# A change to a kernel

A Trainium2 kernel in raw Bass. Each change is traced through the code before it is run; then its result is given, and at the end why.

## The inputs

From the reference program:

~~~python
kernel_name = 'mk_perceiver_d4_seqx_r4_d57b8e'
~~~

The reference program's inputs, by name, type and shape:

~~~text
x: float32 [1, 128, 256]
ctx_1024: float32 [1, 12544, 256]
fside_SxS2_0: float32 [128, 12544]
fside_BxS2_0: float32 [1, 12544]
mask_BxS2_ik0: int32 [1, 12544]
mask_Bx1x1xS2_fk0: float32 [1, 1, 1, 12544]
L0_xattn_q_w: float32 [256, 256]
L0_xattn_q_b: float32 [256]
L0_xattn_k_w: float32 [256, 256]
L0_xattn_k_b: float32 [256]
L0_xattn_v_w: float32 [256, 256]
L0_xattn_v_b: float32 [256]
L0_attn_Wq: float32 [256, 256]
L0_attn_bq: float32 [256]
L0_attn_Wk: float32 [256, 256]
L0_attn_bk: float32 [256]
L0_attn_Wv: float32 [256, 256]
L0_attn_bv: float32 [256]
L0_ffn_Wg: float32 [256, 16]
L0_ffn_bg: float32 [16]
L0_ffn_w1: float32 [16, 256, 256]
L0_ffn_b1: float32 [16, 1]
L0_ffn_w2: float32 [16, 256, 256]
L0_ffn_b2: float32 [16, 1]
L0_ffn_w3: float32 [16, 256, 256]
L0_ffn_b3: float32 [16, 1]
L1_xattn_Wk: float32 [256, 256]
L1_xattn_bk: float32 [256]
L1_xattn_Wv: float32 [256, 256]
L1_xattn_bv: float32 [256]
L1_xattn_Wq: float32 [256, 256]
L1_xattn_bq: float32 [256]
L1_xattn_Wo: float32 [256, 256]
L1_xattn_bo: float32 [256]
L1_attn_Wq: float32 [256, 256]
L1_attn_Wk: float32 [256, 256]
L1_attn_Wv: float32 [256, 256]
L1_attn_Wb: float32 [256, 4]
L1_attn_conv_q_w: float32 [256, 4]
L1_attn_conv_k_w: float32 [256, 4]
L1_attn_conv_v_w: float32 [256, 4]
L1_attn_ms_w3: float32 [256, 3]
L1_attn_ms_w15: float32 [256, 15]
L1_attn_ms_w31: float32 [256, 31]
L1_attn_kernel_mix_w: float32 [192, 64]
L1_attn_channel_mixer_w: float32 [256, 256]
L1_attn_fusion_w1: float32 [268, 512]
L1_attn_fusion_b1: float32 [512]
L1_attn_fusion_w2: float32 [512, 12]
L1_attn_fusion_b2: float32 [12]
L1_attn_o_norm_w: float32 [64]
L1_attn_Wo: float32 [256, 256]
L1_ffn_gate_w: float32 [256, 8]
L1_ffn_w1: float32 [8, 256, 512]
L1_ffn_b1: float32 [8, 512]
L1_ffn_ln1_g: float32 [8, 512]
L1_ffn_ln1_b: float32 [8, 512]
L1_ffn_w2: float32 [8, 512, 256]
L1_ffn_b2: float32 [8, 256]
L1_ffn_ln_g: float32 [256]
L1_ffn_ln_b: float32 [256]
L2_xattn_wq: float32 [256, 256]
L2_xattn_bq: float32 [256]
L2_xattn_wk: float32 [256, 256]
L2_xattn_bk: float32 [256]
L2_xattn_wv: float32 [256, 256]
L2_xattn_bv: float32 [256]
L2_xattn_wo: float32 [256, 256]
L2_xattn_bo: float32 [256]
L2_attn_W: float32 [256, 768]
L2_ffn_w1: float32 [256, 1024]
L2_ffn_b1: float32 [1024]
L2_ffn_w2: float32 [1024, 256]
L2_ffn_b2: float32 [256]
L3_xattn_Wq: float32 [256, 256]
L3_xattn_bq: float32 [256]
L3_xattn_Wk: float32 [256, 256]
L3_xattn_bk: float32 [256]
L3_xattn_Wv: float32 [256, 256]
L3_xattn_bv: float32 [256]
L3_xattn_Wo: float32 [256, 256]
L3_xattn_bo: float32 [256]
L3_attn_ln_w: float32 [256]
L3_attn_ln_b: float32 [256]
L3_attn_w_qkv: float32 [768, 256]
L3_attn_w_out: float32 [256, 256]
L3_ffn_centroids: float32 [8, 256]
L3_ffn_ln_g: float32 [8, 256]
L3_ffn_ln_b: float32 [8, 256]
L3_ffn_w1: float32 [8, 1024, 256]
L3_ffn_b1: float32 [8, 1024]
L3_ffn_w2: float32 [8, 256, 1024]
L3_ffn_b2: float32 [8, 256]
~~~

## The kernel

This version passes the check below. Parts that the changes do not touch are left out, as marked.

~~~python
from contextlib import ExitStack
import numpy as np
import concourse.bass as bass
from concourse import mybir
F32 = mybir.dt.float32
I32 = mybir.dt.int32
F32R = mybir.dt.float32r
ALU = mybir.AluOpType
ACT = mybir.ActivationFunctionType
AX = mybir.AxisListType.X
P = 128
D = 256
DC = D // P
NKEYS = 12544
HX = 16
HD = D // HX
HPC = P // HD
BIG = 1e30
class Module:
    def __init__(self, nc, name):
        self.nc, self.name, self.stack, self.sems = nc, name, ExitStack(), {}
    def sb(self, name, shape, dtype=F32):
        return self.stack.enter_context(self.nc.sbuf_tensor(f"{self.name}_{name}", shape, dtype))
    def ps(self, name, shape=(P, 512), dtype=F32):
        return self.stack.enter_context(self.nc.psum_tensor(f"{self.name}_{name}", list(shape), dtype))
    def sem(self, name):
        if name not in self.sems:
            self.sems[name] = self.nc.alloc_semaphore(f"{self.name}_{name}")
        return self.sems[name]
    def end(self):
        self.nc.clear_and_free_semaphores(list(self.sems.values()))
        self.nc.all_engine_barrier()
        self.stack.close()
KB = 512
NBLK = NKEYS // KB
# ... lines 36 to 43 stand in the diff
    m = Module(nc, name)
    sb, ps, sem = m.sb, m.ps, m.sem
    x, ident = st["x"], st["ident"]
    has_wo = "wo" in w
    xn = sb("xn", [P, D])
    stats = sb("stats", [P, 6])
    mean_var = sb("mean_var", [P, 2])
    rstd = sb("rstd", [P, 2])
    xnT = sb("xnT", [P, DC, P])
    wq, wk, wv = (sb(n, [P, DC, D]) for n in ("wq", "wk", "wv"))
    wo = sb("wo", [P, DC, D]) if has_wo else None
    bias_q, bias_k = sb("bias_q", [P, DC]), sb("bias_k", [P, DC])
    bias_v = sb("bias_v", [P, D])
    bias_o = sb("bias_o", [P, D]) if has_wo else None
    qT = sb("qT", [P, DC, P])
    wk_part, wv_part = sb("wk_part", [P, 2, DC, D], F32R), sb("wv_part", [P, 2, DC, D], F32R)
    q_head = sb("q_head", [P, 2, HX, P], F32R)
    ctx = sb("ctx", [P, 2, DC, KB])
    ctx_part = sb("ctx_part", [P, 2, 2, DC, KB], F32R)
    kT = sb("kT", [P, 2, 2, DC, KB], F32R)
    v = sb("v", [P, 2, KB // P, HX, VW])
    raw = sb("raw", [P, 2, KB], I32 if mask_kind == "int" else F32) if mask_kind else None
    pad = sb("pad", [P, 2, KB]) if mask_kind == "two" else None
    mask = sb("mask", [P, 2, KB]) if mask_kind else None
    block_max = sb("block_max", [P, HX])
    neg_max = sb("neg_max", [P, 2, HX])
    max_step = sb("max_step", [P, HX])
    alpha = sb("alpha", [P, HX])
    prob = sb("prob", [P, P_RING, KB])
    probT = sb("probT", [P, PT_RING, KB])
    oT = sb("oT", [P, 4, P])
    acc = sb("acc", [P, HX, VW])
    rsum = sb("rsum", [P, HX])
    o = sb("o", [P, D])
    o2T = sb("o2T", [P, DC, P])
    p_s = [ps(f"p_s{i}") for i in range(S_RING)]
    p_t = [ps(f"p_t{i}") for i in range(T_RING)]
    p_proj, p_oT = ps("p_proj"), ps("p_oT")
    HIGH, LOW = 0, 1
    PRODUCTS = ((HIGH, HIGH), (LOW, HIGH), (HIGH, LOW))
    LAST = NBLK
    keys = lambda b: TAIL if isinstance(b, int) and b == LAST else KB
    def loads(b, odd):
# ... lines 87 to 92 stand in the diff
        with eng.Fori(1, NBLK // 2) as pair:
            body(pair * 2, 0)
            body(pair * 2 + 1, 1)
        body(LAST, LAST % 2)
    def copied(h):
        return "probT_copied_dve" if h % 4 in DVE_COPIES else "probT_copied_act"
    def copies(b, h):
        mine = [i for i in range(HX) if copied(i) == copied(h)]
        return b * len(mine) + len([i for i in mine if i <= h]) if h >= 0 else \
            b * len(mine) - len([i for i in mine if i - HX > h])
    def copy_turned(e, copy, b, odd, h):
        nk = keys(b)
        e.wait_ge(sem("turned"), b * HX + h + 1)
        if not (isinstance(b, int) and b == 0 and h < PT_RING):
            e.wait_ge(sem("valued"), b * 4 + h // 4 - 1)
        copy(probT[:, h % PT_RING, 0:nk], p_t[h % T_RING][:, 0:nk]).then_inc(sem(copied(h)), 1)
    with nc.Block() as block:
        @block.sync
        def _(e):
            e.dma_start(wq[:], w["wq"].rearrange("(c p) n -> p c n", p=P)).then_inc(sem("q_weights"), 16)
            e.dma_start(bias_q[:], w["bq"]).then_inc(sem("q_weights"), 16)
            e.dma_start(wk[:], w["wk"].rearrange("(c p) n -> p c n", p=P)).then_inc(sem("kv_weights"), 16)
            e.dma_start(bias_k[:], w["bk"]).then_inc(sem("kv_weights"), 16)
            e.dma_start(wv[:], w["wv"].rearrange("(c p) n -> p c n", p=P)).then_inc(sem("kv_weights"), 16)
            e.dma_start(bias_v[:], w["bv"]).then_inc(sem("out_weights"), 16)
            if has_wo:
                e.dma_start(wo[:], w["wo"].rearrange("(c p) n -> p c n", p=P)).then_inc(sem("out_weights"), 16)
                e.dma_start(bias_o[:], w["bo"]).then_inc(sem("out_weights"), 16)
            ctx_dram = w["ctxT"].rearrange("(c p) n -> p c n", p=P)
            def load(b, odd):
                nk = keys(b)
                late = not (isinstance(b, int) and b < 2)
                if late:
                    e.wait_ge(sem("ctx_split"), b - 1)
                e.dma_start(ctx[:, odd, :, 0:nk], ctx_dram[:, :, bass.ds(b * KB, nk)]).then_inc(sem(f"ctx_loaded_{odd}"), 16)
                if mask_kind:
                    if late:
                        e.wait_ge(sem("mask_made"), b - 1)
                    src = w["mask"]
                    if mask_kind == "two":
                        e.dma_start(raw[:, odd, 0:nk], src[:, bass.ds(b * KB, nk)]).then_inc(sem(f"mask_loaded_{odd}"), 16)
                        e.dma_start(pad[:, odd, 0:nk], w["pad"][:, bass.ds(b * KB, nk)].broadcast_to([P, nk])).then_inc(sem(f"mask_loaded_{odd}"), 16)
                    else:
                        e.dma_start(raw[:, odd, 0:nk], src[:, bass.ds(b * KB, nk)].broadcast_to([P, nk])).then_inc(sem(f"mask_loaded_{odd}"), 16)
            over_blocks(e, load)
        @block.gpsimd
        def _(e):
            e.memset(v[:], 0.0).then_inc(sem("v_zero"), 1)
            e.wait_ge(sem("v_zero"), 1)
            e.memset(v[:, :, :, :, HD:HD + 1], 1.0).then_inc(sem("v_ones"), 1)
            def split_ctx(b, odd):
# ... lines 144 to 150 stand in the diff
                e.tensor_tensor(low, ctx[:, odd, :, 0:nk], high.bitcast(F32), ALU.subtract).then_inc(sem("ctx_split"), 1)
            def make_mask(b, odd):
                nk = keys(b)
                e.wait_ge(sem(f"mask_loaded_{odd}"), loads(b, odd) * (32 if mask_kind == "two" else 16))
                if not (isinstance(b, int) and b < 2):
                    used = in_register(e, (b - 1) * HX)
                    e.wait_ge(sem("v_ones"), 1)
                    e.wait_ge(sem("maxed"), used)
                r, q = raw[:, odd, 0:nk], mask[:, odd, 0:nk]
                if mask_kind == "int":
                    i = e.tensor_scalar(q, r, 0.0, -BIG, ALU.is_gt, ALU.mult)
                elif mask_kind == "float":
                    i = e.tensor_scalar(q, r, -1e9, None, ALU.mult)
                else:
                    i = e.tensor_tensor(q, r, pad[:, odd, 0:nk], ALU.add)
                i.then_inc(sem("mask_made"), 1)
            def body(b, odd):
                if not (isinstance(b, int) and b == LAST):
                    split_ctx(b + 1, 1 - odd)
                if mask_kind:
                    make_mask(b, odd)
            split_ctx(0, 0)
            over_blocks(e, body)
        @block.tensor
        def _(e):
            e.wait_ge(sem("normed"), 1)
            for c in range(DC):
                i = e.transpose(p_t[0][:, c * P:(c + 1) * P], xn[:, c * P:(c + 1) * P], ident[:])
            i.then_inc(sem("xn_turned"), 1)
            def project(b, odd, part):
                nk = keys(b)
                if part == 0:
# ... lines 183 to 189 stand in the diff
                if part < 2:
                    for (wp, cp), c, start, stop in steps:
                        i = e.matmul(p_proj[:, 0:nk], wk_part[:, wp, c, part * P:(part + 1) * P],
                                     ctx_part[:, odd, cp, c, 0:nk], start=start, stop=stop)
                if part >= 2:
                    for t in range(2):
                        k0 = ((part - 2) * 2 + t) * P
                        if k0 < nk:
                            for (wp, cp), c, start, stop in steps:
                                i = e.matmul(p_proj[:, t * D:(t + 1) * D], ctx_part[:, odd, cp, c, k0:k0 + P],
                                             wv_part[:, wp, c, :], start=start, stop=stop)
                i.then_inc(sem("projected"), 1)
            def scores(b, odd, h):
                nk = keys(b)
                if not (isinstance(b, int) and b == 0 and h < S_RING):
                    e.wait_ge(sem("exped"), b * HX + h - S_RING + 1)
                for qp, kp in PRODUCTS:
                    i = e.matmul(p_s[h % S_RING][:, 0:nk], q_head[:, qp, h, :], kT[:, odd, kp, h // HPC, 0:nk],
                                 start=(qp, kp) == PRODUCTS[0], stop=(qp, kp) == PRODUCTS[-1])
                i.then_inc(sem("scored"), 1)
            def turn(b, odd, h):
                nk = keys(b)
                e.wait_ge(sem("exped"), b * HX + h + 1)
                if not (isinstance(b, int) and b == 0 and h < T_RING):
                    e.wait_ge(sem(copied(h - T_RING)), copies(b, h - T_RING))
                for t in range(nk // P):
                    i = e.transpose(p_t[h % T_RING][:, t * P:(t + 1) * P], prob[:, h % P_RING, t * P:(t + 1) * P], ident[:])
# ... lines 217 to 222 stand in the diff
                    if s in (max(DVE_COPIES), 3):
                        e.wait_ge(sem(copied(4 * g + s)), copies(b, 4 * g + s))
                for t in range(nk // P):
                    for s in range(4):
                        h = 4 * g + s
                        i = e.matmul(p_oT[VW * s:VW * s + VW, g * P:(g + 1) * P], v[:, odd, t, h, :],
                                     probT[:, h % PT_RING, t * P:(t + 1) * P], start=t == 0, stop=t == nk // P - 1)
                i.then_inc(sem("valued"), 1)
            def turn_out(b, projected):
                e.wait_ge(sem("oT_copied"), b + 1)
                e.wait_ge(sem("proj_copied"), projected)
                if not (isinstance(b, int) and b == 0):
                    e.wait_ge(sem("added"), b)
# ... lines 236 to 261 stand in the diff
                for c in range(DC):
                    i = e.matmul(p_t[1][:, oc * P:(oc + 1) * P], wq[:, c, oc * P:(oc + 1) * P], xnT[:, c, :],
                                 start=c == 0, stop=c == DC - 1)
            i.then_inc(sem("q_made"), 1)
            e.wait_ge(sem("kv_split"), 2)
            for part in range(4):
# ... lines 268 to 278 stand in the diff
                    i = e.transpose(p_t[0][:, c * P:(c + 1) * P], o[:, c * P:(c + 1) * P], ident[:])
                i.then_inc(sem("o2_turned"), 1)
                e.wait_ge(sem("o2T_copied"), 1)
                e.wait_ge(sem("out_weights"), 48)
                for c in range(DC):
                    i = e.matmul(p_proj[:, 0:D], o2T[:, c, :], wo[:, c, :], start=c == 0, stop=c == DC - 1)
                i.then_inc(sem("out_made"), 1)
        @block.scalar
        def _(e):
            e.wait_ge(sem("stats"), 2)
            e.activation(rstd[:, 0:1], rstd[:, 1:2], ACT.Sqrt).then_inc(sem("root"), 1)
            def copy_proj(b, odd, part):
                nk = keys(b)
                e.wait_ge(sem("projected"), b * 4 + part + 1)
                if part < 2:
                    e.activation(kT[:, odd, HIGH, part, 0:nk], p_proj[:, 0:nk], ACT.Identity,
                                 bias=bias_k[:, part:part + 1]).then_inc(sem("k_high"), 1)
                    return
                else:
                    t0 = (part - 2) * 2
                    nt = min(2, max(nk // P - t0, 0))
                    if nt:
                        i = e.activation(v[:, odd, t0:t0 + nt, :, 0:HD],
                                         p_proj[:, 0:nt * D].rearrange("p (t h d) -> p t h d", t=nt, h=HX), ACT.Copy)
                    else:
                        i = e.nop()
                i.then_inc(sem("proj_copied"), 1)
            def body(b, odd):
                first, last = isinstance(b, int) and b == 0, isinstance(b, int) and b == LAST
                nk = keys(b)
                for h in range(HX):
                    e.wait_ge(sem("maxed"), b * HX + h + 1)
                    if not (first and h < P_RING):
                        e.wait_ge(sem("turned"), b * HX + h - P_RING + 1)
                    e.activation(prob[:, h % P_RING, 0:nk], p_s[h % S_RING][:, 0:nk], ACT.Exp,
# ... lines 314 to 327 stand in the diff
            e.wait_ge(sem("kv_weights"), 48)
            e.copy(wk_part[:, HIGH], wk[:]).then_inc(sem("w_high"), 1)
            e.copy(wv_part[:, HIGH], wv[:]).then_inc(sem("w_high"), 1)
# ... lines 331 to 339 stand in the diff
            e.memset(acc[:], 0.0).then_inc(sem("acc_zero"), 1)
            e.memset(neg_max[:], BIG).then_inc(sem("acc_zero"), 1)
            e.wait_ge(sem("bn"), 1)
            e.bn_aggr(mean_var[:], stats[:]).then_inc(sem("stats"), 1)
            e.wait_ge(sem("stats"), 1)
            e.tensor_scalar(rstd[:, 1:2], mean_var[:, 1:2], 1e-5, None, ALU.add).then_inc(sem("stats"), 1)
            e.wait_ge(sem("root"), 1)
            e.reciprocal(rstd[:, 1:2], rstd[:, 0:1]).then_inc(sem("bn"), 1)
            e.wait_ge(sem("bn"), 2)
            e.tensor_scalar(xn[:], x[:], mean_var[:, 0:1], rstd[:, 1:2], ALU.subtract, ALU.mult).then_inc(sem("normed"), 1)
            e.wait_ge(sem("xn_turned"), 1)
            e.tensor_copy(xnT[:].rearrange("p c n -> p (c n)"), p_t[0][:, 0:D]).then_inc(sem("xnT_copied"), 1)
            def k_low(b, odd, part):
                nk = keys(b)
                e.wait_ge(sem("k_high"), b * 2 + part + 1)
                e.scalar_tensor_tensor(kT[:, odd, LOW, part, 0:nk], p_proj[:, 0:nk], bias_k[:, part:part + 1],
                                       kT[:, odd, HIGH, part, 0:nk].bitcast(F32), ALU.add,
                                       ALU.subtract).then_inc(sem("proj_copied"), 1)
            e.wait_ge(sem("q_made"), 1)
            e.wait_ge(sem("q_weights"), 32)
            for c in range(DC):
                e.tensor_scalar(qT[:, c, :], p_t[1][:, c * P:(c + 1) * P], bias_q[:, c:c + 1], float(HD) ** -0.5,
                                ALU.add, ALU.mult).then_inc(sem("q_copied"), 1)
            e.wait_ge(sem("q_copied"), DC)
            for h in range(HX):
                row = st["head_rows"][:, h % HPC:h % HPC + 1]
                e.tensor_scalar(q_head[:, HIGH, h, :], qT[:, h // HPC, :], row, None, ALU.mult).then_inc(sem("q_high"), 1)
            e.wait_ge(sem("kv_weights"), 48)
            e.wait_ge(sem("w_high"), 2)
            for full, part in ((wk, wk_part), (wv, wv_part)):
                e.tensor_tensor(part[:, LOW], full[:], part[:, HIGH].bitcast(F32), ALU.subtract).then_inc(sem("kv_split"), 1)
            e.wait_ge(sem("q_high"), HX)
            for h in range(HX):
                row = st["head_rows"][:, h % HPC:h % HPC + 1]
                e.scalar_tensor_tensor(q_head[:, LOW, h, :], qT[:, h // HPC, :], row,
                                       q_head[:, HIGH, h, :].bitcast(F32), ALU.mult, ALU.subtract).then_inc(sem("q_split"), 1)
            for part in range(2):
                k_low(0, 0, part)
            e.wait_ge(sem("acc_zero"), 2)
            def body(b, odd):
                first, last = isinstance(b, int) and b == 0, isinstance(b, int) and b == LAST
                nk = keys(b)
                if mask_kind:
                    e.wait_ge(sem("mask_made"), b + 1)
                for h in range(HX):
                    made = in_register(e, b * HX + h + 1)
                    if mask_kind:
                        e.wait_ge(sem("acc_zero"), 2)
                    e.wait_ge(sem("scored"), made)
                    s = p_s[h % S_RING][:, 0:nk]
                    if mask_kind:
                        e.tensor_tensor_reduce(s, s, mask[:, odd, 0:nk], 1.0, -3e38, ALU.add, ALU.max,
                                               block_max[:, h:h + 1]).then_inc(sem("head_maxed"), 1)
                    else:
                        e.tensor_reduce(block_max[:, h:h + 1], s, AX, ALU.max).then_inc(sem("head_maxed"), 1)
# ... lines 395 to 416 stand in the diff
                    e.wait_ge(sem("o_turned"), b)
                e.tensor_copy(oT[:].rearrange("p g n -> p (g n)"), p_oT[:]).then_inc(sem("oT_copied"), 1)
            def accumulate(b):
                e.wait_ge(sem("alpha"), b + 1)
                if not (isinstance(b, int) and b == 0):
                    e.wait_ge(sem("added"), b)
                a = acc[:, :, 0:HD + 1]
                e.tensor_tensor(a, a, alpha[:].unsqueeze(2).broadcast_to([P, HX, HD + 1]), ALU.mult).then_inc(sem("scaled"), 1)
                e.wait_ge(sem("scaled"), b + 1)
# ... lines 426 to 436 stand in the diff
            e.tensor_tensor(o[:].rearrange("p (h d) -> p h d", h=HX), acc[:, :, 0:HD],
                            rsum[:].unsqueeze(2).broadcast_to([P, HX, HD]), ALU.mult).then_inc(sem("rsum"), 1)
            e.wait_ge(sem("rsum"), 2)
            e.wait_ge(sem("out_weights"), 48 if has_wo else 16)
            e.tensor_tensor(o[:], o[:], bias_v[:], ALU.add).then_inc(sem("o_final"), 1)
            e.wait_ge(sem("o_final"), 1)
            if has_wo:
                e.wait_ge(sem("o2_turned"), 1)
                e.tensor_copy(o2T[:].rearrange("p c n -> p (c n)"), p_t[0][:, 0:D]).then_inc(sem("o2T_copied"), 1)
                e.tensor_tensor(x[:], x[:], bias_o[:], ALU.add).then_inc(sem("x_biased"), 1)
                e.wait_ge(sem("x_biased"), 1)
                e.wait_ge(sem("out_made"), 1)
                e.tensor_tensor(x[:], x[:], p_proj[:, 0:D], ALU.add)
            else:
                e.tensor_tensor(x[:], x[:], o[:], ALU.add)
    m.end()
def chain(e, sem):
    count = [0]
    def link(i):
        count[0] += 1
        i.then_inc(sem, 1)
        e.wait_ge(sem, count[0])
    return link
def norm_scratch(m, tag):
    return m.sb(f"{tag}_stats", [P, 6]), m.sb(f"{tag}_mean_var", [P, 2]), m.sb(f"{tag}_rstd", [P, 2])
def norm_vector(e, m, link, tag, scratch, src, out, eps=1e-5):
    stats, mean_var, rstd = scratch
    link(e.bn_stats(stats[:], src))
    link(e.bn_aggr(mean_var[:], stats[:]))
    e.tensor_scalar(rstd[:, 1:2], mean_var[:, 1:2], eps, None, ALU.add).then_inc(m.sem(f"{tag}_var"), 1)
    e.wait_ge(m.sem(f"{tag}_root"), 1)
    link(e.reciprocal(rstd[:, 1:2], rstd[:, 0:1]))
    e.tensor_scalar(out, src, mean_var[:, 0:1], rstd[:, 1:2], ALU.subtract, ALU.mult).then_inc(m.sem(f"{tag}_normed"), 1)
def norm_scalar(e, m, tag, scratch):
    rstd = scratch[2]
    e.wait_ge(m.sem(f"{tag}_var"), 1)
    e.activation(rstd[:, 0:1], rstd[:, 1:2], ACT.Sqrt).then_inc(m.sem(f"{tag}_root"), 1)
def turn_chunks(e, ident, bank, src, chunks=DC):
    for c in range(chunks):
        i = e.transpose(bank[:, c * P:(c + 1) * P], src[:, c * P:(c + 1) * P], ident[:])
    return i
def project_turned(e, bank, w, xT, chunks_out=DC, at=0):
    for oc in range(chunks_out):
        for c in range(DC):
            i = e.matmul(bank[:, at + oc * P:at + (oc + 1) * P], w[:, c, oc * P:(oc + 1) * P], xT[:, c, :],
                         start=c == 0, stop=c == DC - 1)
    return i
def project_rows(e, out, xT, w, chunks=DC):
    for c in range(chunks):
        i = e.matmul(out, xT[:, c, :], w[:, c, :], start=c == 0, stop=c == chunks - 1)
    return i
def chunked(w):
    return w.rearrange("(c p) n -> p c n", p=P)
def one_head_attention(nc, st, name, w, kind):
    m = Module(nc, name)
    sb, ps, sem = m.sb, m.ps, m.sem
    x, ident = st["x"], st["ident"]
    columns = kind == "columns"
    scale = float(D) ** -0.5
    scratch = norm_scratch(m, "ln")
    xn, xnT = sb("xn", [P, D]), sb("xnT", [P, DC, P])
    wq, wk, wv = (sb(n, [P, DC, D]) for n in ("wq", "wk", "wv"))
    bq, bk, bv = (sb("bq", [P, DC]), sb("bk", [P, DC]), sb("bv", [P, D])) if columns else (None, None, None)
    mask = sb("mask", [P, P])
    qT, kT, v = sb("qT", [P, DC, P]), sb("kT", [P, DC, P]), sb("v", [P, D])
    s, zero = sb("s", [P, P]), sb("zero", [P, P])
    top, low, total, inv = (sb(n, [P, 1]) for n in ("top", "low", "total", "inv"))
    prob, probT = sb("prob", [P, P]), sb("probT", [P, P])
    p_x, p_q, p_k, p_v, p_s, p_t, p_o = (ps(n) for n in ("p_x", "p_q", "p_k", "p_v", "p_s", "p_t", "p_o"))
    loads = [(wq, chunked(w["wq"])), (wk, chunked(w["wk"])), (wv, chunked(w["wv"])), (mask, w["mask"])]
    if columns:
        loads += [(bq, w["bq"]), (bk, w["bk"]), (bv, w["bv"])]
    with nc.Block() as block:
        @block.sync
        def _(e):
            for t, src in loads:
                e.dma_start(t[:], src).then_inc(sem("weights"), 16)
        @block.tensor
        def _(e):
            e.wait_ge(sem("ln_normed"), 1)
# ... lines 517 to 539 left out
        def _(e):
# ... lines 541 to 543 left out
            for c in range(DC):
                part = p_k[:, c * P:(c + 1) * P]
                i = e.activation(kT[:, c, :], part, ACT.Identity, bias=bk[:, c:c + 1]) if columns else \
                    e.copy(kT[:, c, :], part)
            i.then_inc(sem("k_copied"), 1)
            if not columns:
                e.wait_ge(sem("v_made"), 1)
                e.copy(v[:], p_v[:, 0:D]).then_inc(sem("v_copied"), 1)
# ... lines 552 to 554 left out
        def _(e):
# ... lines 556 to 561 left out
            for c in range(DC):
                part = p_q[:, c * P:(c + 1) * P]
                i = e.tensor_scalar(qT[:, c, :], part, bq[:, c:c + 1], scale, ALU.add, ALU.mult) if columns else \
                    e.tensor_scalar(qT[:, c, :], part, scale, None, ALU.mult)
# ... lines 566 to 592 left out
    sb, ps, sem = m.sb, m.ps, m.sem
# ... lines 594 to 701 left out
def top_two_experts(nc, st, name, w):
    m = Module(nc, name)
    sb, ps, sem = m.sb, m.ps, m.sem
# ... lines 705 to 727 left out
    with nc.Block() as block:
# ... lines 729 to 780 left out
        def _(e):
# ... lines 782 to 784 left out
            for x_ in range(E):
                e.wait_ge(sem("h_made"), x_ + 1)
                e.copy(h[:, x_], p_h[x_ % 2][:]).then_inc(sem("h_copied"), 1)
# ... lines 788 to 852 left out
LEAD = max(TAPS) - 1
def delta_rule_attention(nc, st, name, w):
    m = Module(nc, name)
    sb, ps, sem = m.sb, m.ps, m.sem
    x, ident = st["x"], st["ident"]
    NH, HW = 4, 64
# ... lines 859 to 897 left out
    o, part, oss, oinv = sb("o", [P, NH, HW]), sb("part", [P, NH, HW]), sb("oss", [P, NH]), sb("oinv", [P, 2, NH])
# ... lines 899 to 910 left out
    with nc.Block() as block:
# ... lines 912 to 990 left out
        def _(e):
            norm_scalar(e, m, "ln", scratch)
            e.wait_ge(sem("pads"), 2)
            for i in range(3):
                e.wait_ge(sem("qkv_made"), i + 1)
                e.copy(pre[:, i, :, 3:3 + P], bank[1 + i][:, 0:D].rearrange("p (c n) -> p c n", c=DC)).then_inc(sem("pre_copied"), 1)
# ... lines 997 to 1003 left out
            for n, (dst, b) in enumerate(((kT, 1), (kbT, 2), (qT, 3))):
                e.wait_ge(sem("rows_turned"), n + 1)
                e.copy(flat(dst), bank[b][:, 0:D]).then_inc(sem("turned_copied"), 1)
            e.wait_ge(sem("mixed"), 1)
            e.copy(flat(mixedT), bank[2][:, 0:D]).then_inc(sem("mixed_copied"), 1)
            e.wait_ge(sem("ms_out"), 1)
            e.copy(branch[:, 0].rearrange("p a b -> p (a b)"), bank[3][:, 0:D]).then_inc(sem("ms_copied"), 1)
# ... lines 1011 to 1019 left out
        def _(e):
# ... lines 1021 to 1089 left out
            for s, (n, t) in enumerate(zip(TAPS, taps)):
                for j in range(n):
                    at = LEAD - (n - 1) + j
                    for c in range(DC):
                        src, tap, dst = vpad[:, c, at:at + P], t[:, c, j:j + 1], ms[:, s, c, :]
# ... lines 1095 to 1116 left out
            for j in range(3):
# ... lines 1118 to 1120 left out
                else:
                    link(e.tensor_tensor(part[:], branch[:, j], ww, ALU.mult))
                    link(e.tensor_tensor(o[:], o[:], part[:], ALU.add))
            link(e.tensor_tensor(part[:], o[:], o[:], ALU.mult))
            link(e.tensor_reduce(oss[:], part[:], AX, ALU.add))
# ... lines 1126 to 1139 left out
    sb, ps, sem = m.sb, m.ps, m.sem
# ... lines 1141 to 1217 left out
def window_attention(nc, st, name, w):
    m = Module(nc, name)
    sb, ps, sem = m.sb, m.ps, m.sem
    x, ident = st["x"], st["ident"]
    NH, HW = 4, 64
# ... lines 1223 to 1229 left out
    turn, rot = sb("turn", [P, 2 * NH, HW]), sb("rot", [P, 2 * NH, HW])
# ... lines 1231 to 1240 left out
    with nc.Block() as block:
# ... lines 1242 to 1274 left out
        def _(e):
# ... lines 1276 to 1278 left out
            e.copy(v[:], p_v[:, 0:D]).then_inc(sem("v_copied"), 1)
# ... lines 1280 to 1284 left out
        def _(e):
# ... lines 1286 to 1299 left out
            link(e.tensor_tensor(turn[:, :, 0:H], qk[:, :, H:HW], over(sin, 0, H), ALU.mult))
            link(e.tensor_tensor(turn[:, :, H:HW], qk[:, :, 0:H], over(sin, H, HW), ALU.mult))
            link(e.tensor_tensor(rot[:], qk[:], over(cos, 0, HW), ALU.mult))
            e.tensor_tensor(rot[:], rot[:], turn[:], ALU.add).then_inc(sem("rotated"), 1)
# ... lines 1304 to 1324 left out
def nearest_expert(nc, st, name, w):
    m = Module(nc, name)
    sb, ps, sem = m.sb, m.ps, m.sem
# ... lines 1328 to 1345 left out
    with nc.Block() as block:
# ... lines 1347 to 1356 left out
        def _(e):
# ... lines 1358 to 1364 left out
            def first(x_):
# ... lines 1366 to 1377 left out
            for n in range(E + 1):
                if n < E:
                    first(n)
# ... lines 1381 to 1604 left out
~~~

## The check

Each version is built for the chip and then run in the instruction-level simulator with its race detector on. The run must end, and the outputs must be finite and agree with the reference within bounds. A version can fail by a data race, a semaphore race, a deadlock, NaN or inf, wrong values, a read of memory that it has not written, or a refusal by the build. The simulator fills memory that was never written with NaN and refuses most reads of bytes that still belong to an earlier tile.

## Change 1, to the kernel above

~~~diff
--- before.py
+++ after.py
@@ -36,8 +36,12 @@
 TAIL = NKEYS - NBLK * KB
 S_RING = 4
 T_RING = 2
-P_RING = 4
+P_RING = 8
 PT_RING = 8
+TURN_LAG = 3
+COPY_LAG = 4
+OUT_STEP = 7
+DRAIN = 10
 VW = 32
 DVE_COPIES = (1,)
 def cross_attention(nc, st, name, w, mask_kind):
@@ -87,6 +91,11 @@
         return b // 2 + 1 if isinstance(b, int) else (b - odd) // 2 + 1
     def in_register(eng, value):
         return value if isinstance(value, int) else eng.to_reg(value)
+    def lagging(b, odd, step, lag):
+        h = step - lag
+        if h >= 0:
+            return (b, odd, h) if h < HX else None
+        return None if isinstance(b, int) and b == 0 or h < -HX else (b - 1, 1 - odd, h + HX)
     def over_blocks(eng, body):
         body(0, 0)
         body(1, 1)
@@ -144,7 +153,9 @@
                 nk = keys(b)
                 e.wait_ge(sem(f"ctx_loaded_{odd}"), loads(b, odd) * 16)
                 if not (isinstance(b, int) and b < 2):
-                    e.wait_ge(sem("projected"), (b - 1) * 4)
+                    used = in_register(e, (b - 1) * 4)
+                    e.wait_ge(sem("v_ones"), 1)
+                    e.wait_ge(sem("projected"), used)
                 high, low = ctx_part[:, odd, HIGH, :, 0:nk], ctx_part[:, odd, LOW, :, 0:nk]
                 e.tensor_copy(high, ctx[:, odd, :, 0:nk]).then_inc(sem("ctx_high"), 1)
                 e.wait_ge(sem("ctx_high"), b + 1)
@@ -183,7 +194,7 @@
                     e.wait_ge(sem("ctx_split"), b + 1)
                 if not (isinstance(b, int) and b == 0 and part == 0):
                     e.wait_ge(sem("proj_copied"), b * 4 + part)
-                if part == 1 and not (isinstance(b, int) and b < 2):
+                if part == 2 and not (isinstance(b, int) and b < 2):
                     e.wait_ge(sem("added"), b - 1)
                 steps = [(a, c, c == 0 and a == PRODUCTS[0], c == DC - 1 and a == PRODUCTS[-1])
                          for a in PRODUCTS for c in range(DC)]
@@ -217,6 +228,8 @@
                 i.then_inc(sem("turned"), 1)
             def values(b, odd, g):
                 nk = keys(b)
+                if g == 0:
+                    e.wait_ge(sem("proj_copied"), (b + 1) * 4)
                 if g == 0 and not (isinstance(b, int) and b == 0):
                     e.wait_ge(sem("oT_copied"), b)
                 for s in range(4):
@@ -236,26 +249,27 @@
                 for g in range(4):
                     i = e.transpose(p_proj[:, g * P:(g + 1) * P], oT[:, g, :], ident[:])
                 i.then_inc(sem("o_turned"), 1)
+            def behind(b, odd, step):
+                if step % 4 == 1:
+                    at = lagging(b, odd, step, 9)
+                    if at:
+                        values(at[0], at[1], at[2] // 4)
+                if step % HX == OUT_STEP:
+                    at = lagging(b, odd, step, HX + OUT_STEP)
+                    if at:
+                        turn_out(at[0], 4 * NBLK + 4 if step > HX or isinstance(b, int) and b == LAST else 4 * b + 6)
+                at = lagging(b, odd, step, TURN_LAG)
+                if at:
+                    turn(*at)
             def body(b, odd):
-                first, last = isinstance(b, int) and b == 0, isinstance(b, int) and b == LAST
+                last = isinstance(b, int) and b == LAST
                 for h in range(HX):
                     if h == 0:
-                        e.wait_ge(sem("proj_copied"), (b + 1) * 4)
+                        e.wait_ge(sem("proj_copied"), b * 4 + 2)
                     scores(b, odd, h)
-                    if h % 4 == 3:
-                        if h > 3:
-                            values(b, odd, h // 4 - 1)
-                        elif not first:
-                            values(b - 1, 1 - odd, 3)
-                        if not last:
-                            nb = (b + 1)
-                            project(nb, 1 - odd, h // 4)
-                    if h == 5 and not first:
-                        turn_out(b - 1, 4 * NBLK + 4 if last else 4 * b + 5)
-                    if h >= 2:
-                        turn(b, odd, h - 2)
-                    elif not first:
-                        turn(b - 1, 1 - odd, HX - 2 + h)
+                    behind(b, odd, h)
+                    if h % 4 == 2 and not last:
+                        project(b + 1, 1 - odd, h // 4)
             e.wait_ge(sem("q_weights"), 32)
             e.wait_ge(sem("xnT_copied"), 1)
             for oc in range(DC):
@@ -268,11 +282,8 @@
                 project(0, 0, part)
             e.wait_ge(sem("q_split"), HX)
             over_blocks(e, body)
-            odd = LAST % 2
-            turn(LAST, odd, HX - 2)
-            turn(LAST, odd, HX - 1)
-            values(LAST, odd, 3)
-            turn_out(LAST, 4 * NBLK + 4)
+            for step in range(HX, HX + DRAIN):
+                behind(LAST, LAST % 2, step)
             if has_wo:
                 e.wait_ge(sem("o_final"), 1)
                 for c in range(DC):
@@ -314,14 +325,18 @@
                                  bias=neg_max[:, odd, h:h + 1]).then_inc(sem("exped"), 1)
                     if h % 4 == 3 and not last:
                         copy_proj(b + 1, 1 - odd, h // 4)
-                    if h >= 2:
-                        if (h - 2) % 4 not in DVE_COPIES:
-                            copy_turned(e, e.copy, b, odd, h - 2)
-                    elif not first:
-                        if (h - 2) % 4 not in DVE_COPIES:
-                            copy_turned(e, e.copy, b - 1, 1 - odd, HX - 2 + h)
+                    behind(b, odd, h)
+            def behind(b, odd, step):
+                if step % HX == 2:
+                    at = lagging(b, odd, step, HX + 2)
+                    if at:
+                        rise(at[0])
+                at = lagging(b, odd, step, COPY_LAG)
+                if at and at[2] % 4 not in DVE_COPIES:
+                    copy_turned(e, e.copy, *at)
+            def rise(b):
                 e.wait_ge(sem("stepped"), b + 1)
-                if not first:
+                if not (isinstance(b, int) and b == 0):
                     e.wait_ge(sem("scaled"), b)
                 e.activation(alpha[:], max_step[:], ACT.Exp).then_inc(sem("alpha"), 1)
             e.wait_ge(sem("v_ones"), 1)
@@ -331,9 +346,8 @@
             for part in range(4):
                 copy_proj(0, 0, part)
             over_blocks(e, body)
-            for h in (HX - 2, HX - 1):
-                if h % 4 not in DVE_COPIES:
-                    copy_turned(e, e.copy, LAST, LAST % 2, h)
+            for step in range(HX, HX + DRAIN):
+                behind(LAST, LAST % 2, step)
         @block.vector
         def _(e):
             e.bn_stats(stats[:], x[:]).then_inc(sem("bn"), 1)
@@ -395,22 +409,25 @@
                     e.wait_ge(sem("head_maxed"), b * HX + h + 1)
                     e.scalar_tensor_tensor(neg_max[:, odd, h:h + 1], block_max[:, h:h + 1], -1.0,
                                            neg_max[:, 1 - odd, h:h + 1], ALU.mult, ALU.min).then_inc(sem("maxed"), 1)
-                    if h >= 2:
-                        if (h - 2) % 4 in DVE_COPIES:
-                            copy_turned(e, e.tensor_copy, b, odd, h - 2)
-                    elif not first:
-                        if (h - 2) % 4 in DVE_COPIES:
-                            copy_turned(e, e.tensor_copy, b - 1, 1 - odd, HX - 2 + h)
+                    behind(b, odd, h)
                     if h in (4, 8) and not last:
                         k_low(b + 1, 1 - odd, h // 4 - 1)
-                    if h == 4 and not first:
-                        copy_oT(b - 1)
-                    if h == 6 and not first:
-                        accumulate(b - 1)
                 if not first:
                     e.wait_ge(sem("alpha"), b)
                 e.wait_ge(sem("maxed"), (b + 1) * HX)
                 e.tensor_tensor(max_step[:], neg_max[:, odd, :], neg_max[:, 1 - odd, :], ALU.subtract).then_inc(sem("stepped"), 1)
+            def behind(b, odd, step):
+                if step % HX == OUT_STEP - 1:
+                    at = lagging(b, odd, step, HX + OUT_STEP - 1)
+                    if at:
+                        copy_oT(at[0])
+                if step % HX == OUT_STEP + 1:
+                    at = lagging(b, odd, step, HX + OUT_STEP + 1)
+                    if at:
+                        accumulate(at[0])
+                at = lagging(b, odd, step, COPY_LAG)
+                if at and at[2] % 4 in DVE_COPIES:
+                    copy_turned(e, e.tensor_copy, *at)
             def copy_oT(b):
                 e.wait_ge(sem("valued"), (b + 1) * 4)
                 if not (isinstance(b, int) and b == 0):
@@ -426,11 +443,8 @@
                 e.wait_ge(sem("o_turned"), b + 1)
                 e.tensor_tensor(a, a, p_proj[:].rearrange("p (h d) -> p h d", h=HX)[:, :, 0:HD + 1], ALU.add).then_inc(sem("added"), 1)
             over_blocks(e, body)
-            for h in (HX - 2, HX - 1):
-                if h % 4 in DVE_COPIES:
-                    copy_turned(e, e.tensor_copy, LAST, LAST % 2, h)
-            copy_oT(LAST)
-            accumulate(LAST)
+            for step in range(HX, HX + DRAIN):
+                behind(LAST, LAST % 2, step)
             e.wait_ge(sem("added"), LAST + 1)
             e.reciprocal(rsum[:], acc[:, :, HD]).then_inc(sem("rsum"), 1)
             e.wait_ge(sem("rsum"), 1)
~~~

### Trace

1. Hunks in order.
- Constants: `P_RING = 8`, lags `TURN_LAG = 3`, `COPY_LAG = 4`, `OUT_STEP = 7`, `DRAIN = 10`. `prob` doubles.
- `lagging` is new and returns (block, odd, head) for a step minus a lag.
- `split_ctx`: the threshold goes through a register, with an added wait on `v_ones`.
- `project`: the wait on `added` moves from part 1 to part 2 (bank `p_proj`).
- `values`: group 0 now waits `proj_copied` for the whole block.
- Tensor `body`: `behind` holds values, turn_out and turn; project moves to h = 2, 6, 10, 14; the block starts at `b * 4 + 2`; the tail becomes a drain loop.
- Scalar: `behind` and `rise`; the alpha work moves into the next block's step 2.
- Vector: `behind` holds copy_oT (step 6), accumulate (step 8) and copies with lag 4; `k_low` stays at h = 4 and 8.

2. Space. `prob` goes from 4 to 8 slots of 512 fp32, 8 KiB more per partition. The printed tiles of this module sum to 146,872 bytes with all options on. About 208 KiB is usable, so only the tiles held in `st` are unseen. No sign of a refusal.

3. `lagging` by hand, lag 9, block 1. Step 1 gives h = -8, so (0, 0, 8), group 2. Step 5 gives (0, 0, 12), group 3. Step 9 gives (1, 1, 0) and step 13 gives (1, 1, 4). For block 0 the negative cases return None. In the drain, steps 17 and 21 give groups 2 and 3 of LAST, and step 25 gives h = 16, hence None. Each group is issued once. With lag 23, step 7 gives h = -16; `h < -HX` is false, so it returns (b - 1, ..., 0), one turn_out per block, and step 23 covers LAST.

4. Rings in block 0. Is `prob` reused too early? exp(h) waits `turned` >= h - 7, which matches eight slots. Is `probT` safe? copy(8) overwrites slot 0 and waits `valued` >= 1, which values group 0 meets at tensor step 9; that group needs copies 0 to 3, the last at scalar step 7, which needs turn(3) at tensor step 6. Turn(3) needs copy(1) at vector step 5, which needs scores(5). All of these lie behind the tensor queue's position, so block 0 moves on.

5. Projection in block 0, for block 1. Tensor step 2 issues part 0, waiting `proj_copied` >= 4. Scalar step 3 makes `k_high`, and vector step 4 runs `k_low(1, 1, 0)`, raising the count to 5. Tensor step 6 issues part 1, waiting for 5; scalar step 7 copies it high; vector step 8 runs `k_low(1, 1, 1)`, raising it to 6. Tensor step 10 waits for 6. In block 0 no turn_out sits between, so this closes, and block 1 starts with its wait for `1 * 4 + 2` = 6 met.

6. Is the wider `split_ctx` wait harmful? `v_ones` is incremented earlier by the same queue and stays at 1, so the wait passes; `used` for b = 2 is 4, the same threshold as before. Nothing changes in order there.

7. Now block 1, where the first turn_out appears. Tensor step 7: `scores(1, 1, 7)`, then `turn_out(0, 4 * 1 + 6)`, since step > HX is false and b is not LAST. Its lines are `e.wait_ge(sem("oT_copied"), b + 1)` and `e.wait_ge(sem("proj_copied"), projected)`, thus `proj_copied` >= 10.

8. Who brings `proj_copied` to 10? Blocks 0 and 1 give four each, 8 in all. Parts 0 and 1 of block 2 give 9 and 10. For part < 2 the scalar's `copy_proj` increments only `k_high` and returns; the increment of `proj_copied` comes from `k_low`. So the tenth is `k_low(2, 0, 1)`. No other increment can stand in: part 2 of block 2 is projected only at tensor step 10.

9. When does that `k_low` run? In the vector body, `if h in (4, 8) and not last: k_low(b + 1, 1 - odd, h // 4 - 1)`. Part 1 comes at h = 8, after that trip's `e.wait_ge(sem("scored"), made)` with made = 1 * 16 + 8 + 1 = 25. The 25th `scored` is `scores(1, 1, 8)`, which the tensor queue issues at step 8, after the turn_out of step 7.

10. The cycle: the tensor queue at step 7 waits for `proj_copied` = 10; that needs vector step 8; vector step 8 waits for `scored` = 25; that needs tensor step 8. Could the tensor engine pass the wait? The Trainium skill's tensor page says its reorder window pulls only weight loads ahead, while matmuls stay in program order; and a queue stopped at a semaphore wait issues nothing beyond it. The cycle holds.

11. A second cycle lies in the same vector trip. At h = 8, `behind` precedes `k_low`; it runs `accumulate(0)`, which includes `e.wait_ge(sem("o_turned"), b + 1)`. `o_turned` is incremented by that turn_out, whose wait needs the `k_low` written after accumulate. So even with `scored` at 25 the vector queue would stop before giving the tenth increment.

12. Does anything fail earlier? Moving `added` to part 2 agrees with turn_out falling between parts 1 and 2: project(2, ..., 2) would wait `added` >= 1. `rise(0)` at scalar step 2 of block 1 needs `stepped` >= 1, given at the end of vector block 0. copy_oT(0) at vector step 6 needs `valued` >= 4: group 3 is at tensor step 5 of block 1, and it needs copies up to h = 15, scalar step 3, which needs turn(15) at tensor step 2. Copy 13 is at vector step 1. All reachable. The early `proj_copied` >= 2 at the start is met only by the two `k_low` of block 0, since part 2 is projected after them. No race appears before the stop.

13. Weighing. Block 0 and the first seven steps of block 1 run with ordered accesses. At step 7 of block 1 the threshold `4 * b + 6` asks for a part whose low half the vector engine makes only at step 8. This does not depend on timing, so every schedule stops there. The forecast is a deadlock, met before any output is written.

Verdict before the run: it deadlocks (chance of passing: 3 in 100).

### Result

The version deadlocked.

~~~text
DeadlockException: Deadlock detected!
simulate(): machine quiescent with 18 timeline(s) still parked — deadlock:
  Core 0: ACT waits for DVE, DVE waits for PE, PE waits for ACT.
  The program has branches, so an instruction said to be still to come may never run.
  Core 0: ACT is stuck at I-1879 (EventSemaphore, just before kernel.py:324): L0x_maxed (Sem114) is 24 and must be >= 25. DVE I-25
~~~

## Trying a fix

Steps 10 and 11 found it. The message's `L0x_maxed` at 24, needing 25, is ACT at block 1, head 8; the text is cut at DVE. Moving both `k_low` calls to steps 3 and 7 feeds `turn_out`'s threshold before `scores` 8 and `accumulate`, keeping `OUT_STEP` and `DRAIN`.

~~~diff
--- before.py
+++ after.py
@@ -411,6 +411,6 @@
                                            neg_max[:, 1 - odd, h:h + 1], ALU.mult, ALU.min).then_inc(sem("maxed"), 1)
                     behind(b, odd, h)
-                    if h in (4, 8) and not last:
-                        k_low(b + 1, 1 - odd, h // 4 - 1)
+                    if h in (3, 7) and not last:
+                        k_low(b + 1, 1 - odd, h // 4)
                 if not first:
                     e.wait_ge(sem("alpha"), b)
~~~

At vector step 7, `k_low` waits for `k_high` from scalar step 7, which needs only `maxed` of head 7 and the part projected at tensor step 6. `proj_copied` reaches `4 * b + 6` and `turn_out` proceeds before `accumulate` at step 8. Part 0 closes likewise at step 3. The drain covers steps 22 to 24 and no space changes. The remaining risk is a race in later blocks that the stop hid; the traced waits order each bank's accesses. Chance of passing: 88 in 100.

The patched version passed the check.

The run confirms that the deadlock is gone; the patched version was not run on a chip. The patch cures the fault and keeps the change. The vector queue waits for `k_high` a step earlier. Moving part 0 was not tested alone. `OUT_STEP = 8` is another place by hand. The forecast's "needs only" is false: from block 1 on, scalar step 7 also waits `turned` >= `b * HX + h - P_RING + 1`, which the turn at tensor step 2 of the same block meets.

## Why change 1 failed

The rule comes from the code: each queue stops at its wait, so no increment that meets a threshold may stand behind work that the waiting queue issues later. The old kernel had `4 * b + 5` at h = 5, met by the `k_low` at h = 4. A chip would hang too; the Trainium skill's page on debugging hangs names unsatisfiable semaphore waits as a cause.

The trace in hindsight. The forecast of a deadlock was right. Steps 8 to 10 decided it. The space sum of step 2 recounts to 146,872 bytes, with the tiles in `st` unseen. The second cycle of step 11 is also real in the code; the patched version lacks it, with `k_low` at 7 and accumulate still at 8. The printed part of the message says that PE waits for ACT and names no semaphore for PE; `proj_copied` is incremented by ACT too, for parts 2 and 3, but the increment missing here is the `k_low` of step 8. The failing run reached head 8 of block 1, as steps 4, 5 and 12 held, and the passing run bears out that the later blocks and the drain close as well.

To carry over. When a software pipeline's lags move a wait, count which increment meets its threshold and at which step of the other queue it is issued. Then check that this step does not itself need something that the waiting queue issues later.
